# A change to a kernel

A Trainium2 kernel in Tile. Each change is traced through the code before it is run; then its result is given, and at the end why.

## The reference

~~~python
import numpy as np
import jax
import jax.numpy as jnp
def _softmax(x, axis=-1):
    return jax.nn.softmax(x, axis=axis)
def _gelu(x):
    return jax.nn.gelu(x, approximate=True)
def _silu(x):
    return jax.nn.silu(x)
def _sigmoid(x):
    return jax.nn.sigmoid(x)
def _layernorm(x, axis=-1, eps=1e-05):
    m = jnp.mean(x, axis=axis, keepdims=True)
    v = jnp.var(x, axis=axis, keepdims=True)
    return (x - m) / jnp.sqrt(v + eps)
def _scatter_add(tgt, idx, src, axis=0):
    return tgt.at[idx].add(src)
def _segment_sum(src, seg, n):
    return jax.ops.segment_sum(src, seg, n)
kernel_name = 'mk_xattn_ffn_d1_seqx_r4_2a1544'
def setup_inputs(seed: int=0):
    np.random.seed(seed)
    _w = jnp.asarray
    def _rec_inputs():
        import jax
        import jax.numpy as jnp
        _rk = jax.random.key(seed)
        x = 7.22e-05 + 1 * jax.random.normal(jax.random.fold_in(_rk, 1), (16, 100, 512), jnp.float32)
        _lenS = 100 - jax.random.randint(jax.random.fold_in(_rk, 7), (16,), 0, max(1, 100 // 4) + 1, jnp.int32)
        _lenS2 = 361 - jax.random.randint(jax.random.fold_in(_rk, 8), (16,), 0, max(1, 361 // 4) + 1, jnp.int32)
        _ctx_2048P = jax.random.normal(jax.random.fold_in(_rk, 11), (16, 16, 512), jnp.float32)
        _ctx_2048c = jax.random.dirichlet(jax.random.fold_in(_rk, 511), 0.3 * jnp.ones((16,), jnp.float32), (16, 361))
        _ctx_2048t = jnp.einsum('bsk,bkd->bsd', _ctx_2048c, _ctx_2048P)
        _ctx_2048t = _ctx_2048t * jax.lax.rsqrt(jnp.mean(jnp.square(_ctx_2048t)) + 1e-12) * 0.953939
        ctx_2048 = -0.000514642 + 1.00011 * (_ctx_2048t + 0.3 * jax.random.normal(jax.random.fold_in(_rk, 611), (16, 361, 512), jnp.float32))
        return (x, ctx_2048)
    x, ctx_2048 = _rec_inputs()
    def _L0_xattn_setup():
        import jax, jax.numpy as jnp
        import numpy as np
        D_MODEL = 512
        NUM_HEADS = 16
        HEAD_DIM = D_MODEL // NUM_HEADS
        def _fq_sym(x, axis):
            s = jnp.max(jnp.abs(x), axis=axis, keepdims=True) / 127.0
            s = jnp.maximum(s, 1e-08)
            q = jnp.clip(jnp.round(x / s), -127.0, 127.0) * s
            return x + jax.lax.stop_gradient(q - x)
        def _fq_unsigned(x, axis):
            s = jnp.max(x, axis=axis, keepdims=True) / 255.0
            s = jnp.maximum(s, 1e-08)
            q = jnp.clip(jnp.round(x / s), 0.0, 255.0) * s
            return x + jax.lax.stop_gradient(q - x)
        key = jax.random.key(seed)
        ks = jax.random.split(key, 8)
        B, N, M, C = (2, 512, 128, D_MODEL)
        return {'x': jax.random.normal(ks[0], (B, N, C), jnp.float32), 'cond': jax.random.normal(ks[1], (B, M, C), jnp.float32), 'Wq': jax.random.normal(ks[2], (C, C), jnp.float32) * 0.02, 'bq': jnp.zeros((C,), jnp.float32), 'Wkv': jax.random.normal(ks[3], (C, 2 * C), jnp.float32) * 0.02, 'bkv': jnp.zeros((2 * C,), jnp.float32), 'Wp': jax.random.normal(ks[4], (C, C), jnp.float32) * 0.02, 'bp': jnp.zeros((C,), jnp.float32)}
    _L0_xattn_all = _L0_xattn_setup()
    _L0_xattn_in = {k: v for k, v in _L0_xattn_all.items() if k in ('Wq', 'bq', 'Wkv', 'bkv', 'Wp', 'bp')}
    del _L0_xattn_all
    def _L0_ffn_setup():
        import jax, jax.numpy as jnp
        import numpy as np
        NORM_EPS = 1e-05
        def _quant_input(x):
            s = 127.0 / jnp.clip(jnp.max(jnp.abs(x), axis=-1, keepdims=True), 1e-05, None)
            return jnp.clip(jnp.round(x * s), -128.0, 127.0) / s
        def _rmsnorm(x, w, eps):
            return x * jax.lax.rsqrt(jnp.mean(x * x, axis=-1, keepdims=True) + eps) * w
        key = jax.random.key(seed)
        k0, k1, k2 = jax.random.split(key, 3)
        dim, hidden = (512, 1408)
        x = jax.random.normal(k0, (4, 512, dim), dtype=jnp.float32)
        w13 = jax.random.normal(k1, (2 * hidden, dim), dtype=jnp.float32) * 0.02
        w2 = jax.random.normal(k2, (dim, hidden), dtype=jnp.float32) * 0.02
        norm_w = jnp.ones((hidden,), dtype=jnp.float32)
        return {'x': x, 'w13': w13, 'w2': w2, 'norm_w': norm_w}
    _L0_ffn_all = _L0_ffn_setup()
    _L0_ffn_in = {k: v for k, v in _L0_ffn_all.items() if k in ('w13', 'w2', 'norm_w')}
    del _L0_ffn_all
    return {'x': x, 'ctx_2048': ctx_2048, 'L0_xattn_Wq': _L0_xattn_in['Wq'], 'L0_xattn_bq': _L0_xattn_in['bq'], 'L0_xattn_Wkv': _L0_xattn_in['Wkv'], 'L0_xattn_bkv': _L0_xattn_in['bkv'], 'L0_xattn_Wp': _L0_xattn_in['Wp'], 'L0_xattn_bp': _L0_xattn_in['bp'], 'L0_ffn_w13': _L0_ffn_in['w13'], 'L0_ffn_w2': _L0_ffn_in['w2'], 'L0_ffn_norm_w': _L0_ffn_in['norm_w']}
def reference(x, ctx_2048, L0_xattn_Wq, L0_xattn_bq, L0_xattn_Wkv, L0_xattn_bkv, L0_xattn_Wp, L0_xattn_bp, L0_ffn_w13, L0_ffn_w2, L0_ffn_norm_w):
    import jax
    import jax.numpy as jnp
    def _L0_xattn_ref(x, cond, Wq, bq, Wkv, bkv, Wp, bp):
        import jax, jax.numpy as jnp
        import numpy as np
        D_MODEL = 512
        NUM_HEADS = 16
        HEAD_DIM = D_MODEL // NUM_HEADS
        def _fq_sym(x, axis):
            s = jnp.max(jnp.abs(x), axis=axis, keepdims=True) / 127.0
            s = jnp.maximum(s, 1e-08)
            q = jnp.clip(jnp.round(x / s), -127.0, 127.0) * s
            return x + jax.lax.stop_gradient(q - x)
        def _fq_unsigned(x, axis):
            s = jnp.max(x, axis=axis, keepdims=True) / 255.0
            s = jnp.maximum(s, 1e-08)
            q = jnp.clip(jnp.round(x / s), 0.0, 255.0) * s
            return x + jax.lax.stop_gradient(q - x)
        B, N, C = x.shape
        H, hd = (NUM_HEADS, HEAD_DIM)
        q = (x @ Wq + bq).reshape(1, B * N, H, hd)
        kv = (cond @ Wkv + bkv).reshape(1, -1, 2, H, hd)
        k, v = (kv[:, :, 0], kv[:, :, 1])
        scale = 1.0 / np.sqrt(hd).astype(np.float32)
        q = jnp.transpose(q * scale, (0, 2, 1, 3))
        k = jnp.transpose(k, (0, 2, 1, 3))
        v = jnp.transpose(v, (0, 2, 1, 3))
        q = _fq_sym(q, axis=-1)
        k = _fq_sym(k, axis=-1)
        v = _fq_sym(v, axis=2)
        attn = jnp.einsum('bhqd,bhkd->bhqk', q, k)
        attn = jax.nn.softmax(attn.astype(jnp.float32), axis=-1)
        attn = _fq_unsigned(attn, axis=-1)
        out = jnp.einsum('bhqk,bhkd->bhqd', attn, v)
        out = jnp.transpose(out, (0, 2, 1, 3)).reshape(B, N, C)
        return out @ Wp + bp
    def _L0_ffn_ref(x, w13, w2, norm_w):
        import jax, jax.numpy as jnp
        import numpy as np
        NORM_EPS = 1e-05
        def _quant_input(x):
            s = 127.0 / jnp.clip(jnp.max(jnp.abs(x), axis=-1, keepdims=True), 1e-05, None)
            return jnp.clip(jnp.round(x * s), -128.0, 127.0) / s
        def _rmsnorm(x, w, eps):
            return x * jax.lax.rsqrt(jnp.mean(x * x, axis=-1, keepdims=True) + eps) * w
        xq = _quant_input(x)
        x13 = jnp.einsum('bsd,fd->bsf', xq, w13)
        x1, x3 = jnp.split(x13, 2, axis=-1)
        gated = jnp.square(jax.nn.relu(x1)) * x3
        inner = _rmsnorm(gated, norm_w, NORM_EPS)
        iq = _quant_input(inner)
        out = jnp.einsum('bsh,dh->bsd', iq, w2)
        return out
    x = x + _L0_xattn_ref(_layernorm(x, axis=-1), ctx_2048, L0_xattn_Wq, L0_xattn_bq, L0_xattn_Wkv, L0_xattn_bkv, L0_xattn_Wp, L0_xattn_bp)
    x = x + _L0_ffn_ref(_layernorm(x, axis=-1), L0_ffn_w13, L0_ffn_w2, L0_ffn_norm_w)
    return x
_drawn_inputs = setup_inputs
def setup_inputs(seed=0):
    import zlib
    import numpy as np
    out = dict(_drawn_inputs(seed))
    spreads = {'L0_xattn_bq': (0.0, 2.0),
     'L0_xattn_bkv': (0.0, 0.1),
     'L0_xattn_bp': (0.0, 0.1),
     'L0_ffn_norm_w': (1.0, 0.2)}
    factors = {'L0_xattn_Wq': 3.69}
    for name, (base, spread) in spreads.items():
        noise = np.random.default_rng([zlib.crc32(name.encode()), seed]).standard_normal(out[name].shape)
        drawn = base * np.exp(spread * noise) if base else spread * noise
        out[name] = jnp.asarray(drawn.astype(out[name].dtype))
    for name, factor in factors.items():
        out[name] = (out[name] * factor).astype(out[name].dtype)
    return out
~~~

## The kernel

This version passes the check below. Parts that the changes do not touch are left out, as marked.

~~~python
import math
from contextlib import ExitStack
import concourse.bass as bass
import concourse.tile as tile
from concourse import mybir
from concourse.masks import make_identity
from concourse._compat import with_exitstack
F32 = mybir.dt.float32
F32R = mybir.dt.float32r
F16 = mybir.dt.float16
BF16 = mybir.dt.bfloat16
I8 = mybir.dt.int8
# ... lines 13 to 15 left out
AX = mybir.AxisListType
PSUM = bass.MemoryType.PSUM
DRAM = bass.MemoryType.DRAM
P = 128
C = 512
H = 16
HD = 32
NQ = 1600
NK = 5776
KB = 126
NB = 46
NKP = NB * KB
NT = 13
# ... lines 29 to 33 left out
LAG = 3
WHEN = {
    "context": -5.3, "high": -2.3, "low": -2.0, "max": 0.9, "keep": 1.3, "scale": 1.0, "inverse": 1.35,
    "round": 1.5, "values": 1.35, "split": 1.9, "turn": 7.8, "first": 9.3, "every": 3.2, "load": -7.1,
    "stats": -5.0, "root": -3.6, "apply": -1.9, "move": 0.15, "project": 1.6, "codes": 2.5, "store": 4.0,
    "finish": 1.6, "spread": 0.6, "divide": 0.9, "copy": 1.4, "last": 4.0,
# ... lines 40 to 43 left out
def xattn_ffn(ctx: ExitStack, tc: tile.TileContext, xin, ctxt, wq, bq, wkv, bkv, wp, bp, w13, w2, nw, out):
    nc = tc.nc
    qscale = 1.0 / math.sqrt(HD)
    dram = ctx.enter_context(tc.tile_pool(name="dram", bufs=1, space=DRAM))
    const = ctx.enter_context(tc.tile_pool(name="const", bufs=1))
# ... lines 49 to 59 left out
    with tc.tile_pool(name="mask", bufs=1) as mask:
# ... lines 61 to 75 left out
    def bias_parts(f, dst, p0=0):
# ... lines 77 to 79 left out
        nc.vector.tensor_scalar(f, f, m1, None, ALU.mult)
        nc.vector.scalar_tensor_tensor(dst, dst.bitcast(F32), m0, f, ALU.mult, ALU.add)
    def split(raw, hi, lo, eng):
        nc.scalar.copy(hi, raw)
        eng.tensor_tensor(lo, raw, hi.bitcast(F32), ALU.subtract)
    sv_all = const.tile([P, 4], F32, name="sv_all")
    og = const.tile([P, NT, 2 * HD], F32, name="og")
# ... lines 87 to 89 left out
    genp = gen.enter_context(tc.tile_pool(name="genp", bufs=1, side="right"))
    kb0 = genp.tile([P, NB * P // 2], F32, name="kb0")
    vraw = genp.tile([P, NB + 4, P], F32, name="vraw")
# ... lines 93 to 96 left out
    stack = [window.tile([P, 8, 3 * HD], BF16, name=f"stack{i}") for i in range(2)]
    qTs, kTs = [], []
    for i in range(2):
        qTs.append(window.tile([3 * HD, NQ], BF16, name=f"qT{i}"))
        kTs.append(window.tile([3 * HD, NKP], BF16, name=f"kT{i}"))
    att = ctx.enter_context(ExitStack())
    main = att.enter_context(tc.tile_pool(name="main", bufs=1))
    bkv_r = main.tile([P, 2 * P], F32R, name="bkv_r")
    qs = main.tile([P, NT, H], F32, name="qs")
    nqs = main.tile([P, NT, H], F32, name="nqs")
    qsp = main.tile([P, H // 2], F32, name="qsp")
    nqsp = main.tile([P, H // 2], F32, name="nqsp")
    usum = main.tile([P, 2, 50], F32, name="usum")
# ... lines 110 to 119 left out
    fin = {}
    exp_ = {}
    live = False
    def load(g, t):
        if g < H // G and t < NB:
            cbs[g, t] = genp.tile([P, 4, P], F32, name=f"cb_{g}_{t}", tag="cb", bufs=3)
            nc.scalar.dma_start(cbs[g, t], ctxt[:, t])
    def prefetch(g, i):
        if i < 4:
            if i == 0:
                wts_g[g] = genp.tile([P, 4, 2 * P], F32, name=f"wkv_{g}", tag="wkv", bufs=1)
# ... lines 131 to 133 left out
    def first_max(t):
        if t % 2 == 0:
            batch["am", 0, t // 2] = ring.tile([P, 2, G], F32, name=f"am_0_{t}", tag="am", bufs=3)
        nc.vector.tensor_reduce(
            batch["am", 0, t // 2][:, t % 2, :],
            batch["pp", 0, t][:, P:].rearrange("p (h d) -> p h d", d=HD),
            AX.X,
            ALU.max,
            apply_absolute_value=True,
        )
    def first_keep(t):
        pp = batch.pop(("pp", 0, t))
        k = NB + t % 4
        nc.scalar.copy(vraw[:, t : k + 1 : k - t, :], pp.rearrange("p (two c) -> p two c", two=2))
    def unit_pe(g, t, kb):
        if t == 0 and kb == 0:
            kint[g] = kints[g % 2]
            ks[g] = ring.tile([P, NB, G], F32, name=f"ks_{g}", tag="ks")
        if kb == 0 and t % 2 == 0:
            batch["pp", g] = psa.tile([P, 2, 2 * P], F32, name=f"pp_{g}_{t}", tag="pp")
        pp = batch["pp", g][:, t % 2, :]
        nc.tensor.matmul(pp, cbs[g, t][:, kb, :], wts_g[g][:, kb, :], start=(kb == 0), stop=False)
        if kb == 3:
            nc.tensor.matmul(
                pp,
                (ones_l if t == NB - 1 else ones_m)[32 * g : 32 * g + 2, :],
                bkv_r[32 * g : 32 * g + 2, :],
                start=False,
                stop=True,
            )
    def pair_max(g, u):
        batch["am", g, u] = ring.tile([P, 2, G], F32, name=f"am_{g}_{u}", tag="am", bufs=3)
        nc.vector.tensor_reduce(
            batch["am", g, u],
            batch["pp", g][:, :, P:].rearrange("p t (h d) -> p t h d", d=HD),
            AX.X,
            ALU.max,
            apply_absolute_value=True,
        )
    def pair_keep(g, u):
        pp = batch.pop(("pp", g))
        k = NB // 2 + u % 2
        nc.scalar.copy(
            vraw.rearrange("p (u t) c -> p u t c", t=2)[:, u : k + 1 : k - u],
            pp.rearrange("p t (two c) -> p two t c", two=2),
        )
    def keys_scale(g, u):
        (nc.gpsimd if live else nc.vector).tensor_scalar(
            ks[g][:, 2 * u : 2 * u + 2, :], batch.pop(("am", g, u)), 1.0 / 127.0, 1e-8, ALU.mult, ALU.max
        )
    def keys_inverse(g, u):
        batch["rs", g, u] = ring.tile([P, 2, G], F32, name=f"rs_{g}_{u}", tag="rs", bufs=3)
        nc.vector.reciprocal(batch["rs", g, u], ks[g][:, 2 * u : 2 * u + 2, :])
    def keys_round(g, u):
        k = NB + (2 * u) % 4
        kv = vraw[:, k : k + 2, :].rearrange("p t (h d) -> p (t h) d", d=HD)
        nc.gpsimd.tensor_tensor(
            kv,
            kv,
            batch.pop(("rs", g, u)).rearrange("p t h -> p (t h)").unsqueeze(2).broadcast_to([P, 2 * G, HD]),
            ALU.mult,
        )
# ... lines 196 to 208 stand in the diff
    def values_turn(g, pool):
        fin["pt"] = pool.tile([P, P], F32, name=f"vmt_{g}", tag="tr")
        nc.tensor.transpose(fin["pt"], fin["vm"], ident_f)
    def values_scale(g):
        vmx = genp.tile([P, 1], F32, name=f"vmx_{g}", tag="vmx", bufs=1)
        nc.vector.reduce_max(vmx, fin["pt"], axis=AX.X)
        nc.vector.tensor_scalar(sv_all[:, g : g + 1], vmx, 1.0 / 127.0, 1e-8, ALU.mult, ALU.max)
        fin["rsv"] = genp.tile([P, 1], F32, name=f"rsv_{g}", tag="rsv", bufs=1)
        nc.vector.reciprocal(fin["rsv"], sv_all[:, g : g + 1])
    def values_diag(g):
        fin["diag"] = genp.tile([P, P], F32, name=f"diag_{g}", tag="vm", bufs=1)
        nc.gpsimd.tensor_scalar(fin["diag"], ident_f, fin["rsv"], None, ALU.mult)
    def values_spread(g, pool):
        fin["pb"] = pool.tile([P, P], F32, name=f"rsvb_{g}", tag="tr")
        nc.tensor.matmul(fin["pb"], ones_f, fin["diag"], start=True, stop=True)
    def values_keep(g):
        fin["rsvb"] = genp.tile([P, P], F32, name=f"rsvs_{g}", tag="vp", bufs=1)
        nc.scalar.copy(fin["rsvb"], fin["pb"])
    def values_divide(g, t0, t1, c0=0, c1=P):
        v = vraw[:, t0:t1, c0:c1]
        by = fin["rsvb"][:, c0:c1].unsqueeze(1).broadcast_to([P, t1 - t0, c1 - c0])
        (nc.gpsimd if live else nc.vector).tensor_tensor(v, v, by, ALU.mult)
    def values_round(g, t0, t1, c0=0, c1=P):
        nc.scalar.copy(v8[:, t0:t1, c0:c1], vraw[:, t0:t1, c0:c1])
    def next_stack():
        exp_["n"] = exp_.get("n", 0) + 1
        return stack[exp_["n"] % 2]
    def keys_split(h, c0, parts=(0, 1, 2)):
        g, hh = divmod(h, G)
        n = min(8, NB - c0)
        if 0 in parts:
            if c0 == 0:
                kT[h] = kTs[h % 2]
            exp_["st", h, c0] = next_stack()
            exp_["kd", h, c0] = ring.tile([P, 8, HD], F32, name=f"kd_{h}_{c0}", tag="kd", bufs=1)
            ki = kint[g][:, c0 : c0 + n, hh * HD : (hh + 1) * HD]
            sc_ = ks[g][:, c0 : c0 + n, hh : hh + 1].broadcast_to([P, n, HD])
        kd = exp_["kd", h, c0][:, :n, :]
        st = [exp_["st", h, c0][:, :n, i * HD : (i + 1) * HD] for i in range(3)]
        if 0 in parts:
            nc.gpsimd.tensor_tensor(kd, ki, sc_, ALU.mult)
            nc.gpsimd.tensor_tensor(st[0], ki, sc_, ALU.mult)
        if 1 in parts:
            nc.gpsimd.tensor_tensor(st[1], kd, st[0], ALU.subtract)
            nc.gpsimd.tensor_tensor(kd, kd, st[0], ALU.subtract)
        if 2 in parts:
            nc.gpsimd.tensor_tensor(st[2], kd, st[1], ALU.subtract)
    def keys_turn(h, c0, pool):
        n = min(8, NB - c0)
        st = exp_.pop(("st", h, c0))
        pt = exp_["pt", h, c0] = pool.tile([3 * HD, 8, P], BF16, name=f"kt_{h}_{c0}", tag="tr")
        for b in range(n):
            nc.tensor.transpose(pt[:, b, :], st[:, b, :], ident_b)
    def keys_keep(h, c0):
        n = min(8, NB - c0)
        nc.scalar.copy(
            kT[h][:, c0 * KB : (c0 + n) * KB].rearrange("p (b k) -> p b k", k=KB), exp_.pop(("pt", h, c0))[:, :n, 2:]
        )
    def query_load(h, c0=0, c1=NQ):
        qT[h] = qTs[h % 2]
        for r in range(3):
            nc.scalar.dma_start(qT[h][r * HD : (r + 1) * HD, c0:c1], q_dram[h * HD : (h + 1) * HD, c0:c1])
    def values_copy(h, i):
        hh = h % G
        if i == 0:
            v16[h] = ring.tile([P, NB, HD], F16, name=f"v16_{h}", tag="v16")
        b0, b1 = (0, NB // 2) if i == 0 else (NB // 2, NB)
        nc.gpsimd.tensor_copy(v16[h][:, b0:b1, :], v8[:, b0:b1, hh * HD : (hh + 1) * HD])
    def values_sum(h, pool):
        ps = exp_["vs", h] = pool.tile([NB, HD], F32, name=f"vs_{h}", tag="tr")
        for d in range(HD):
            nc.tensor.matmul(ps[:, d : d + 1], v16[h][:, :, d], neg1, start=True, stop=True)
    def values_sum_keep(h):
        ps = exp_.pop(("vs", h))
        exp_["s32", h] = ring.tile([NB, HD], F32, name=f"s32_{h}", tag="s32", bufs=1)
        exp_["row0", h] = ring.tile([NB, HD], F16, name=f"row0_{h}", tag="row0", bufs=1)
        nc.scalar.copy(exp_["s32", h], ps)
        nc.scalar.copy(exp_["row0", h], exp_["s32", h])
        nc.scalar.dma_start(v16[h][0:1, :, :], exp_["row0", h])
    def values_rest(h):
        r = exp_["row1", h] = ring.tile([NB, HD], F16, name=f"row1_{h}", tag="row1", bufs=1)
        nc.gpsimd.tensor_tensor(r, exp_.pop(("s32", h)), exp_.pop(("row0", h)), ALU.subtract)
    def values_rest_keep(h):
        nc.scalar.dma_start(v16[h][1:2, :, :], exp_.pop(("row1", h)))
# ... lines 293 to 313 left out
    def piece_high(k):
        c, i, kb = order[k] if k < 24 else (3, 0, k - 24)
        nc.scalar.copy(last_w[c][0][:, i * 4 + kb, :], staging(k, (*CH, C)[c]))
# ... lines 317 to 323 left out
    with (
        tc.tile_pool(name="pro", bufs=2) as pro,
        tc.tile_pool(name="pps", bufs=1, space=PSUM) as pps,
        tc.manual_schedule(),
    ):
# ... lines 329 to 342 left out
        def context_high(t):
            raw = parts[f"cr_{t}"].rearrange("p (k c) -> p k c", c=P)
            parts["h", t] = pro.tile([P, 4, P], F32R, name=f"ch_{t}", tag="ch", bufs=3)
            nc.scalar.copy(parts["h", t], raw)
        def context_low(t):
            raw = parts.pop(f"cr_{t}").rearrange("p (k c) -> p k c", c=P)
            lo = parts["l", t] = pro.tile([P, 4, P], F32R, name=f"cl_{t}", tag="cl", bufs=3)
            (nc.vector if t % 3 else nc.gpsimd).tensor_tensor(lo, raw, parts["h", t].bitcast(F32), ALU.subtract)
        def first_unit(t):
            hi, lo = parts.pop(("h", t)), parts.pop(("l", t))
# ... lines 353 to 372 left out
        def norm_apply(t):
            mv, sd = pairs.pop(("mv", t)), pairs.pop(("sd", t))
            nc.vector.reciprocal(sd, sd)
            xn = pairs["xn", t]
            nc.vector.tensor_scalar(xn, xn, mv[:, 0:1], sd, ALU.subtract, ALU.mult)
        def query_transpose(t):
            pt = pps.tile([P, 4, P], F32, name=f"xnt_{t}", tag="xnt")
            xn = pairs.pop(("xn", t))
# ... lines 381 to 383 left out
        def query_move(t):
            pt = pairs.pop(("xT", t))
            xh = pairs["xh", t] = pro.tile([P, 4, P], F32R, name=f"xh_{t}", tag="xh")
            xl = pairs["xl", t] = pro.tile([P, 4, P], F32R, name=f"xl_{t}", tag="xl")
            nc.scalar.copy(xh, pt)
            nc.vector.tensor_tensor(xl, pt, xh.bitcast(F32), ALU.subtract)
        def query_project(t):
            xh, xl = pairs.pop(("xh", t)), pairs.pop(("xl", t))
# ... lines 392 to 396 left out
        def query_codes(t):
            pq = pairs.pop(("pq", t)).rearrange("p (h d) -> p h d", d=HD)
            am = pro.tile([P, H], F32, name=f"qam_{t}", tag="qam")
            nc.vector.tensor_reduce(am, pq, AX.X, ALU.max, apply_absolute_value=True)
            nc.vector.tensor_scalar(qs[:, t, :], am, qscale / 127.0, 1e-8, ALU.mult, ALU.max)
            nc.vector.tensor_scalar(nqs[:, t, :], qs[:, t, :], -1.0, None, ALU.mult)
            rq = pro.tile([P, H], F32, name=f"rq_{t}", tag="rq", bufs=1)
            nc.vector.reciprocal(rq, qs[:, t, :])
            nc.vector.tensor_scalar(rq, rq, qscale, None, ALU.mult)
            qi = pairs["qi", t] = pro.tile([P, C], I8, name=f"qi_{t}", tag="qi", bufs=1)
            nc.vector.tensor_tensor(
                qi.rearrange("p (h d) -> p h d", d=HD), pq, rq.unsqueeze(2).broadcast_to([P, H, HD]), ALU.mult
            )
        def query_store(t):
            q16 = pro.tile([P, C], BF16, name=f"q16_{t}", tag="q16", bufs=1)
            nc.scalar.copy(q16, pairs.pop(("qi", t)))
            q16T = pro.tile([P, 4, P], BF16, name=f"q16T_{t}", tag="q16T")
            nc.sync.dma_start_transpose(q16T, q16)
            nc.sync.dma_start(q_dram[:, t * P : (t + 1) * P].rearrange("(g c) t -> c g t", c=P), q16T)
        jobs = []
        def at(when, fn, *args):
            jobs.append((when, len(jobs), fn, args))
        for i in (0, 1):
            staged(f"wk_{i}", wkv[:, 0, 2 * i : 2 * i + 2, :].rearrange("p k c -> p (k c)"))
        for g in range(4):
            nc.scalar.dma_start(
                bkv_f[32 * g : 32 * g + 2, :], bkv[:, g * 2 * P : (g + 1) * 2 * P].broadcast_to([2, 2 * P])
            )
        kint[0] = kints[0]
        ks[0] = ring.tile([P, NB, G], F32, name="ks_0", tag="ks")
        def halve_weights(name, hi, lo, eng):
            raw = parts.pop(name)
            split(raw.rearrange("p (k c) -> p k c", c=hi.shape[-1]) if len(hi.shape) > 2 else raw, hi, lo, eng)
        for i in (0, 1):
            k = slice(2 * i, 2 * i + 2)
            at(-2.5, halve_weights, f"wk_{i}", wkh[:, k, :], wkl[:, k, :], nc.vector)
        for g in range(4):
            k = slice(32 * g, 32 * g + 2)
            at(-0.5 if g == 0 else 4 + g, bias_parts, bkv_f[k, :], bkv_r[k, :], 32 * g)
        for i in range(4):
            at(i + 0.5, staged, f"wq_{i}", wq[:, i, :])
            at(i + 2.5, halve_weights, f"wq_{i}", wqh[:, i, :], wql[:, i, :], nc.gpsimd)
        at(5.5, staged, "bq", bq.broadcast_to([2, C]), 2)
        at(8.0, lambda: bias_parts(parts.pop("bq")[0:2], bq_r))
        for t in range(NB):
            at(max(t + WHEN["context"], -3.0), context, t)
            at(max(t + WHEN["high"], -2.0), context_high, t)
            at(max(t + WHEN["low"], -2.0), context_low, t)
            at(t, first_unit, t)
            at(t + WHEN["max"], first_max, t)
            at(t + WHEN["keep"], first_keep, t)
            if t % 2:
                u = t // 2
                at(t + WHEN["scale"], keys_scale, 0, u)
                at(t + WHEN["inverse"], keys_inverse, 0, u)
# ... lines 452 to 458 stand in the diff
                at(t + WHEN["turn" if t < NB - 1 else "last"], keys_keep, 0, c0)
        for t in range(NT):
            n = WHEN["first"] + WHEN["every"] * t
            for name, fn in (
                ("load", norm_load),
                ("stats", norm_stats),
                ("root", norm_root),
                ("apply", norm_apply),
                ("move", query_move),
                ("project", query_project),
                ("codes", query_codes),
                ("store", query_store),
            ):
                at(max(n + WHEN[name], -2.0), fn, t)
            at(n, query_transpose, t)
        n = WHEN["first"] + WHEN["every"] * 7 + WHEN["store"] + 4
        at(n, query_load, 0, 0, 8 * P)
        for i in range(2):
            at(20 + 10 * i, nc.gpsimd.memset, codes[i], 1024.0)
        n = NB + WHEN["finish"] - 1
        at(n, values_turn, 0, pps)
        at(n, values_scale, 0)
        at(n, values_diag, 0)
        at(n + WHEN["spread"], values_spread, 0, pps)
        at(n + WHEN["spread"], values_keep, 0)
        for i in range(4):
            at(n + WHEN["divide"] + 0.3 * i, values_divide, 0, NB * i // 4, NB * (i + 1) // 4)
            at(n + WHEN["divide"] + 0.3 * i + 0.1, values_round, 0, NB * i // 4, NB * (i + 1) // 4)
        at(n + WHEN["copy"], values_copy, 0, 0)
        at(n + WHEN["copy"] + 0.6, values_copy, 0, 1)
        for i in range(4):
            at(NB - 5 + i, prefetch, 1, i)
        for job in sorted(jobs, key=lambda job: job[:2]):
            job[2](*job[3])
        pair = qs[:, NT - 1, :].rearrange("p (a two) -> p a two", two=2)
        nc.vector.tensor_copy(qsp[0:64, :], pair[0:64, :, 0])
        nc.vector.tensor_copy(qsp[64:P, :], pair[64:P, :, 1])
        nc.vector.tensor_scalar(nqsp, qsp, -1.0, None, ALU.mult)
    live = True
    late = att.enter_context(tc.tile_pool(name="late", bufs=1, reuse_waits="tile"))
    score = [late.tile([P, NKP], F32, name=f"score{i}") for i in range(2)]
    for s in score:
        nc.gpsimd.memset(s[:, NK:], -1e30)
    small = att.enter_context(tc.tile_pool(name="small", bufs=4))
    psa = ctx.enter_context(tc.tile_pool(name="psa", bufs=1, space=PSUM, reuse_waits="tile"))
    scores_ps = att.enter_context(ExitStack())
    sps = scores_ps.enter_context(tc.tile_pool(name="sps", bufs=1, space=PSUM, reuse_waits="tile"))
    with tc.manual_schedule():
        tiles = []
        for hp in range(H // 2):
# ... lines 509 to 511 left out
        plan = [{"pool": [], "turn": [], "pe": [], "dve": [], "act0": [], "act": []} for _ in range(NTI + 8)]
        def put(n, where, fn, *args, first=False):
            plan[n][where].insert(0 if first else len(plan[n][where]), lambda: fn(*args))
        def plan_keys(h, n, c0):
            put(n, "pool", keys_split, h, c0)
            put(n + 1, "turn", keys_turn, h, c0, psa)
            put(n + 1, "act0", keys_keep, h, c0)
        def plan_values(h, n0, n1):
            put(n0, "pool", values_copy, h, 0)
            put(n1, "pool", values_copy, h, 1)
            put(n1 + 1, "turn", values_sum, h, psa)
            put(n1 + 1, "act0", values_sum_keep, h)
            put(n1 + 2, "pool", values_rest, h)
            put(n1 + 2, "act", values_rest_keep, h)
# ... lines 526 to 535 left out
        def open_last():
# ... lines 537 to 544 left out
            last["og"] = pool.tile([P, NT, 2 * HD], F32, name="og7")
# ... lines 546 to 548 left out
        def weight_scale(kb):
            w = last["wp"][:, kb, :]
            nc.gpsimd.tensor_scalar(w, w, sv_all[:, kb : kb + 1], None, ALU.mult)
# ... lines 552 to 559 left out
        def part_keep(j):
            r = height[j]
            nc.scalar.copy(last["oT"][:, :, :r], last.pop("pt")[:, 0:3, :r])
        def part_project(j, i, kb):
# ... lines 564 to 566 left out
            c = slice(i * 2 * P, (i + 1) * 2 * P)
            a, b = (last["oT"][:, kb, :r], last["wp"][:, kb, c]) if kb < 3 else (ones_f[0:1, :r], last["bp"][:, c])
            nc.tensor.matmul(last["po"][:r, c], a, b, start=(kb == 0), stop=(kb == 3))
        def part_add(j):
            r = height[j]
            nc.vector.tensor_tensor(last["x"][:r], last.pop("po")[:r], last["x"][:r], ALU.add)
# ... lines 573 to 579 left out
        def keep_warm(h):
            busy = psa.tile([P, C], F32, name="warm", tag="pp")
            for _ in range(2):
                nc.tensor.matmul(busy, ident_b[0 : 3 * HD, :], kT[h][:, 0:C], start=True, stop=True)
# ... lines 584 to 599 left out
        def norm_weights():
            nc.scalar.dma_start(T["nw"], nw.broadcast_to([P, HID]))
        def tiny(t, r, i, n=1):
            return T["tiny"][:r, t % 2, i : i + n]
        def turn_ps(name, dtype, shape):
            T["turn"] = T.get("turn", 0) + 1
            if tail_ps and T["turn"] % 2:
# ... lines 607 to 612 left out
        def a_turn(t):
            r = height[t]
            pt = turn_ps(f"ott_{t}", F32, [P, P])
            for i, o in enumerate((og, last["og"])):
                if t < NT - 1:
                    nc.tensor.matmul(pt[64 * i : 64 * i + 64, :], o[:, t, :], ident_f, start=True, stop=True)
                else:
                    for j in (0, 1):
                        q = slice(j * 64, j * 64 + 64)
                        p0 = 64 * i + HD * j
                        nc.tensor.matmul(pt[p0 : p0 + HD, :r], o[q, t, 0:HD], ident_f[q, q], start=True, stop=True)
            nc.scalar.copy(last["oT"][:, t % 3, :r], pt[:, :r])
# ... lines 625 to 628 left out
        def a_norm(t):
            r = height[t]
            x1 = T["x1", t]
            nc.vector.tensor_tensor(x1[:r], T.pop(("po", t))[:r], x1[:r], ALU.add)
# ... lines 633 to 635 left out
        def a_codes(t):
# ... lines 637 to 640 left out
            nc.vector.tensor_reduce(top, xn[:r], AX.X, ALU.max, apply_absolute_value=True)
            nc.vector.tensor_scalar(am, top, 1e-5 * math.sqrt(1e-5), 1.0 / 127.0, ALU.max, ALU.mult)
            nc.vector.reciprocal(am, am)
            nc.vector.tensor_scalar(xn[:r], xn[:r], am, MAGIC, ALU.mult, ALU.add)
            nc.vector.tensor_scalar(T["hq"][:r], xn[:r], MAGIC, None, ALU.subtract)
            nc.scalar.activation(sd, var, AF.Sqrt, bias=eps_t[:r])
        def a_scale(t):
# ... lines 648 to 651 left out
            nc.vector.tensor_scalar(i1, top, sd, 1e-5, ALU.mult, ALU.max)
            nc.vector.tensor_scalar(i1, i1, 1.0 / 127.0, None, ALU.mult)
        def a_keep(t):
# ... lines 655 to 659 left out
            if t > 1:
                nc.scalar.copy(hT[:, :, :r], ph[:, :, :r])
            else:
                nc.vector.tensor_copy(hT, ph)
        def b_up(t, c):
# ... lines 665 to 667 left out
            p1 = tail_ps[0].tile([P, 512], F32, name=f"p1_{t}_{c}", tag="p1", bufs=2)
            p3 = tail_ps[0].tile([P, 512], F32, name=f"p3_{t}_{c}", tag="p3", bufs=2)
# ... lines 670 to 683 left out
            nc.gpsimd.tensor_tensor(rw[:r, :w], rl[:r, :w], T["nw"][:r, c0 : c0 + w], ALU.mult)
            T["c", t, c] = (p3, rl, rw)
        def b_gate(t, c):
# ... lines 687 to 690 left out
            p3, rl, rw = T.pop(("c", t, c))
            i1 = T["inv1"][:r, t : t + 1]
            nc.vector.scalar_tensor_tensor(rl[:r, :w], p3[:r, :w], i1, rl[:r, :w], ALU.mult, ALU.mult)
            nc.scalar.activation(rl[:r, :w], rl[:r, :w], AF.Square, accum_out=tiny(t, r, 10 + c))
            nc.vector.scalar_tensor_tensor(g, p3[:r, :w], i1, rw[:r, :w], ALU.mult, ALU.mult)
            nc.vector.tensor_reduce(tiny(t, r, 13 + c), g, AX.X, ALU.max, apply_absolute_value=True)
        def b_codes(t):
# ... lines 698 to 700 left out
            nc.vector.tensor_scalar(s1, tiny(t, r, 10), tiny(t, r, 11), tiny(t, r, 12), ALU.add, ALU.add)
# ... lines 702 to 704 left out
            nc.vector.tensor_scalar(inv2, top, rr, 1e-5, ALU.mult, ALU.max)
            nc.vector.tensor_scalar(inv2, inv2, 1.0 / 127.0, None, ALU.mult)
            nc.vector.reciprocal(s1, inv2)
            nc.vector.tensor_tensor(s1, s1, rr, ALU.mult)
            for f0, f1 in ((0, 768), (768, HID)):
                nc.vector.tensor_scalar(g[:r, f0:f1], g[:r, f0:f1], s1, MAGIC, ALU.mult, ALU.add)
                nc.vector.tensor_scalar(gq[:r, f0:f1], g[:r, f0:f1], MAGIC, None, ALU.subtract)
        def b_turn(t):
            r = height[t]
            gq, gT = T["gq"], T["gT"]
            for f0 in range(0, NF, 4):
                n = min(4, NF - f0)
                pg = turn_ps(f"pg_{t}_{f0}", BF16, [P, 4, P])
                for i in range(n):
                    nc.tensor.transpose(pg[:, i, :r], gq[:r, (f0 + i) * P : (f0 + i + 1) * P], ident_b[:r, :r])
                nc.scalar.copy(gT[:, f0 : f0 + n, :r], pg[:, :n, :r])
        def b_down(t):
            r = height[t]
            gT = T["gT"]
            py = T["py", t] = psa.tile([P, C], F32, name=f"py_{t}", tag="oacc")
# ... lines 725 to 729 left out
        def b_out(t):
            r = height[t]
            py, x1 = T.pop(("py", t)), T.pop(("x1", t))
            nc.vector.scalar_tensor_tensor(x1[:r], py[:r], tiny(t, r, 19), x1[:r], ALU.mult, ALU.add)
            nc.sync.dma_start(out[t * P : t * P + r, :], x1[:r])
        for g in range(H // G):
            base = g * 50
            h = g * G
            for hx, starts in zip(range(h + 1, min(h + 5, H)), KEYS):
                for i in range(6):
                    plan_keys(hx, base + starts[i], 8 * i)
            if g == 0:
                put(2, "act", query_load, h, 8 * P, NQ)
                put(1, "turn", values_sum, h, psa)
                put(1, "act0", values_sum_keep, h)
                put(2, "pool", values_rest, h, first=True)
                put(2, "act0", values_rest_keep, h)
            for hx, n0, n1, n2 in ((h + 1, 5, 4, 8), (h + 2, 18, 18, 20), (h + 3, 30, 30, 32), (h + 4, 43, 50, 50)):
                if hx < H:
                    put(base + n0, "act", query_load, hx)
                    plan_values(hx, base + n1, base + n2)
            if g + 1 == H // G:
                for kb in range(4):
                    put(base + 4, "act", weight_load, kb)
                    put(base + 6, "pool", weight_scale, kb)
                for j in range(NT):
                    n = base + 6 + 3 * j
                    put(n - 1, "act", part_load, j, True)
                    put(n + 1, "turn", part_turn, j)
                    put(n + 1, "act0", part_keep, j)
                    put(n + 1, "act", part_load, j, False)
                    for kb in range(4):
                        put(n + 2, "pe", part_project, j, 0, kb)
                        put(n + 3, "pe", part_project, j, 1, kb)
                    if len(plan[n + 1]["turn"]) == 1:
                        for kb in range(4):
                            put(n + 1, "pe", keep_busy, kb == 0, "tr")
                    put(n + 3, "dve", part_add, j)
                    put(n + 4, "act0", part_store, j)
                for k in range(8):
                    n = base + (38 + k // 2 if k < 6 else 42)
                    put(n, "act", piece_load, k)
                    put(n + 2, "act", piece_high, k)
                    put(n + 3, "pool", piece_low, k)
                for k in range(8, 15):
                    put(base + 41 + k // 2, "act", piece_load, k)
                put(base + 46, "act", open_tail)
                for n in range(base + 45, base + 50):
                    for kb in range(3 if n == base + 49 else 4):
                        put(n, "pe", keep_busy, kb == 0)
                put(base + 47, "act", norm_weights)
                put(base + 46, "act", a_load, 0)
                put(base + 46, "act", a_load, 1)
                put(base + 48, "act", piece_load, 15)
                put(base + 48, "turn", a_turn, 0)
                put(base + 49, "pe", a_project, 0)
                put(base + 49, "turn", a_turn, 1)
                break
            for u in range(NB // 2):
                plan_pair(g + 1, u, base + 2 * u)
            x = base + NB - 1
# ... lines 791 to 798 stand in the diff
            put(x + 3, "turn", values_spread, g + 1, psa)
            put(x + 3, "act0", values_keep, g + 1)
            put(x + 4, "pool", values_divide, g + 1, 0, NB, 0, HD)
            put(x + 4, "act", values_round, g + 1, 0, NB, 0, HD)
            for i in range(12):
                n = x + (6 + (i - 1) // (2 if g + 2 < H // G else 4) if i else 4)
                put(n, "pool", values_divide, g + 1, 4 * i, min(4 * i + 4, NB), HD, P)
                put(n, "act", values_round, g + 1, 4 * i, min(4 * i + 4, NB), HD, P)
            if g + 2 < H // G:
                for i in range(4):
                    put(x + 1 + i, "act", prefetch, g + 2, i)
        rTs = {}
        oacc = {}
        WINDOWS = (
            ((0, 0, 0), (1, 1, 8), (0, 1, 8), (0, 1, 16), (0, 1, 14)),
            ((0, 0, 0), (1, 0, 8), (0, 2, 8), (0, 1, 16), (0, 1, 14)),
        )
        def av(n, a, b):
            h, t = tiles[n]
            if t < NT - 1:
                if t == 0 and a == 0:
                    oacc[h] = psa.tile([P, NT, HD], F32, name=f"oacc_{h}", tag="oacc")
                for bl in range(a, b):
                    nc.tensor.matmul(
                        oacc[h][:, t, :],
                        rTs[n, bl // 23][:, bl % 23, :],
                        v16[h][:, bl, :],
                        start=(bl == 0),
                        stop=(bl == NB - 1),
                    )
            else:
                for i in (0, 1):
                    for bl in range(a, b):
                        nc.tensor.matmul(
                            oacc[h][i * 64 : (i + 1) * 64, t, :],
                            rTs[n, bl // 23][:, bl % 23, i * 64 : (i + 1) * 64],
                            v16[h + i][:, bl, :],
                            start=(bl == 0),
                            stop=(bl == NB - 1),
                        )
            if b == NB and (t == NT - 1 or (t == NT - 2 and h % 2 == 1)):
                evacuate(h, n, 0 if h < H - 1 else 10)
            elif b == NB and h == H - 1 and t in (5, 9):
                evacuate(h, n, 0 if t == 5 else 6)
        def evacuate(h, n, t0):
            i = h % 2
            to = og if h < H - 2 else last["og"]
# ... lines 846 to 865 stand in the diff
                o_dram[0 : 12 * P, c0 : c0 + 2 * HD].rearrange("(t p) c -> p t c", p=P), og[:, 0:12, :]
            )
            for j in (0, 1):
                nc.sync.dma_start(
                    o_dram[12 * P : NQ, c0 + j * HD : c0 + (j + 1) * HD], og[j * 64 : (j + 1) * 64, 12, 0:HD]
                )
        def exponentials(which, i):
            n, sc, cd, nb, s1 = which
            b0 = i * NB // 2
            b1 = b0 + NB // 2
            nc.scalar.activation(
                cd[:, b0:b1, :].bitcast(U8).rearrange("p b (k two) -> p b k two", two=2)[:, :, 2:, 0],
                sc[:, b0 * KB : b1 * KB].rearrange("p (b k) -> p b k", k=KB),
                AF.Exp,
                bias=nb,
                scale=s1,
                accum_out=usum[:, i, n % 50 : n % 50 + 1],
            )
            r = late.tile([P, NB // 2, P], F16, name=f"rT_{n}_{i}", tag="rT", bufs=4)
# ... lines 885 to 891 stand in the diff
            if n == NTI - 46:
                open_last()
            for fn in todo["pool"]:
                fn()
            h, t = tiles[n]
            sc = score[n % 2]
            cd = codes[n % 2]
            mx = small.tile([P, 5], F32, name=f"mx_{n}", tag="mx")
            col = 0
            quarters = list(todo["pe"])
            for c in range(5):
                w = CHUNKS[n % 2][c]
                which = (n + c) % 2
                sl = sps.tile([P, 1024 if which else 1536], F32, name=f"sl_{n}_{c}", tag=f"sl{which}")
                for x0 in range(0, w, 512):
                    x1 = min(w, x0 + 512)
                    if t < NT - 1:
                        nc.tensor.matmul(
                            sl[:, x0:x1],
                            qT[h][:, t * P : (t + 1) * P],
                            kT[h][:, col + x0 : col + x1],
                            start=True,
                            stop=True,
                        )
                    else:
                        for i in (0, 1):
                            nc.tensor.matmul(
                                sl[i * 64 : (i + 1) * 64, x0:x1],
                                qT[h + i][:, t * P : NQ],
                                kT[h + i][:, col + x0 : col + x1],
                                start=True,
                                stop=True,
                            )
                nc.vector.tensor_scalar(
                    sc[:, col : col + w], sl[:, :w], 1.0, None, ALU.mult, ALU.max, accum_out=mx[:, c : c + 1]
                )
                col += w
                turn, units, blocks = WINDOWS[n % 2][c]
                if turn:
                    for fn in todo["turn"]:
                        fn()
                    for fn in todo["act0"]:
                        fn()
# ... lines 935 to 942 stand in the diff
                if c == 0 and n >= LAG:
                    ready.append((n - LAG, 0))
                while blocks and ready:
                    m, b0 = ready.pop(0)
                    b1 = min(NB, b0 + blocks)
                    av(m, b0, b1)
                    blocks -= b1 - b0
                    if b1 < NB:
                        ready.insert(0, (m, b1))
                if c == 3:
                    m1 = small.tile([P, 1], F32, name=f"m1_{n}", tag="m1")
                    nc.gpsimd.tensor_scalar(m1, mx[:, 0:1], mx[:, 1:2], mx[:, 2:3], ALU.max, ALU.max)
            for fn in todo["dve"]:
                fn()
            for fn in todo["act"]:
                fn()
            s1 = qs[:, t, h : h + 1] if t < NT - 1 else qsp[:, h // 2 : h // 2 + 1]
            s2 = nqs[:, t, h : h + 1] if t < NT - 1 else nqsp[:, h // 2 : h // 2 + 1]
            m2 = small.tile([P, 1], F32, name=f"m2_{n}", tag="m2")
            nb = small.tile([P, 1], F32, name=f"nb_{n}", tag="nb")
            nc.gpsimd.tensor_scalar(m2, mx[:, 3:4], mx[:, 4:5], m1, ALU.max, ALU.max)
            nc.gpsimd.tensor_scalar(nb, m2, s2, LN255, ALU.mult, ALU.add)
            pend = (n, sc, cd, nb, s1)
            exponentials(pend, 0)
        def parts(k0, k1):
            for k in range(k0, k1):
                piece_high(k)
                piece_low(k, nc.vector if k % 2 else nc.gpsimd)
                for after in range(k + 1, 35):
                    if k >= 11 and slot(after) == slot(k):
                        piece_load(after, nc.sync)
                        break
        scores_ps.close()
        tail_ps.append(ctx.enter_context(tc.tile_pool(name="tps", bufs=1, space=PSUM, reuse_waits="tile")))
        exponentials(pend, 1)
        piece_load(16, nc.sync)
        a_norm(0)
        a_codes(0)
        av(NTI - 3, 0, NB)
        a_project(1)
        for i in range(3):
            keep_busy(i == 0, "tr")
        a_keep(0)
        a_norm(1)
        a_codes(1)
        a_scale(0)
        b_up(0, 0)
        a_keep(1)
# ... lines 991 to 998 left out
        for c in (1, 2):
            last_w[c] = [wts.tile([P, 8, CH[c]], F32R, name=f"w13{p}_{c}") for p in "hl"]
# ... lines 1001 to 1108 left out
def kernel(**inputs):
# ... lines 1110 to 1113 left out
    for i, a in enumerate(_layout(inputs)):
        arrays[f"in_{i}"] = a
        args.append(nc.dram_tensor(f"in_{i}", a.shape, mybir.dt.from_np(a.dtype), kind="ExternalInput").ap())
    args.append(nc.dram_tensor("out_0", (NQ, C), F32, kind="ExternalOutput").ap())
# ... lines 1118 to 1121 left out
~~~

## The check

Each version is built for the chip and then run in the instruction-level simulator with its race detector on. The run must end, and the outputs must be finite and agree with the reference within bounds. A version can fail by a data race, a semaphore race, a deadlock, NaN or inf, wrong values, a read of memory that it has not written, or a refusal by the build. The simulator fills memory that was never written with NaN and refuses most reads of bytes that still belong to an earlier tile. Tile gives a tile its slot at its first write; tiles of one tag take their slots in the order in which the code first writes them, while other ready work may be reordered; a deadlock over slots is found when the kernel is built.

## Change 1, to the kernel above

~~~diff
--- before.py
+++ after.py
@@ -196,13 +196,12 @@
         mb = magic.unsqueeze(1).broadcast_to([P, 2, P])
         nc.gpsimd.tensor_tensor(vraw[:, k : k + 2, :], vraw[:, k : k + 2, :], mb, ALU.add)
         nc.gpsimd.tensor_tensor(kint[g][:, 2 * u : 2 * u + 2, :], vraw[:, k : k + 2, :], mb, ALU.subtract)
-    def values_max(g, t0):
-        t1 = min(t0 + (4 if live else 8), NB)
-        if t0 == 0:
+    def values_max(g, t0, t1, c0=0, c1=P):
+        if t0 == 0 and c0 == 0:
             fin["vm"] = genp.tile([P, P], F32, name=f"vm_{g}", tag="vm", bufs=1)
-        vm = fin["vm"] if t0 == 0 else genp.tile([P, P], F32, name=f"vp_{g}_{t0}", tag="vp", bufs=1)
+        vm = fin["vm"][:, c0:c1] if t0 == 0 else genp.tile([P, P], F32, name=f"vp_{g}_{t0}", tag="vp", bufs=1)
         nc.vector.tensor_reduce(
-            vm, vraw[:, t0:t1, :].rearrange("p t c -> p c t"), AX.X, ALU.max, apply_absolute_value=True
+            vm, vraw[:, t0:t1, c0:c1].rearrange("p t c -> p c t"), AX.X, ALU.max, apply_absolute_value=True
         )
         if t0:
             nc.vector.tensor_tensor(fin["vm"], fin["vm"], vm, ALU.max)
@@ -452,7 +451,7 @@
                 at(t + WHEN["round"], keys_round, 0, u)
             if t % 8 == 7 or t == NB - 1:
                 c0 = t // 8 * 8
-                at(t + WHEN["values"], values_max, 0, c0)
+                at(t + WHEN["values"], values_max, 0, c0, t + 1)
                 for i in range(3):
                     at(t + WHEN["split"] + (i if t < NB - 1 else 0.5 * i), keys_split, 0, c0, (i,))
                 at(t + WHEN["turn" if t < NB - 1 else "last"], keys_turn, 0, c0, pps)
@@ -791,8 +790,10 @@
             for n in range(x + 1, base + 50):
                 for _ in range(4):
                     put(n, "pe", keep_warm, h + 3)
-            for i in range(12):
-                put(base + (42 if i == 9 else min(NB, 4 * i + 4)), "dve", values_max, g + 1, 4 * i)
+            for i in range(8):
+                put(base + 30 + 12 * i // 7, "dve", values_max, g + 1, 0, 30, 16 * i, 16 * i + 16)
+            put(base + 43, "dve", values_max, g + 1, 30, 38)
+            put(base + 46, "dve", values_max, g + 1, 38, NB)
             put(x + 2, "turn", values_turn, g + 1, psa)
             put(x + 2, "dve", values_scale, g + 1)
             put(x + 3, "pool", values_diag, g + 1, first=True)
@@ -846,20 +847,29 @@
             n1 = n % 50 + 1
             t1 = tiles[n][1] + 1
             k = t1 - t0
+            c = slice(i * HD, (i + 1) * HD)
             ru = small.tile([P, 13], F32, name=f"ru_{h}_{t0}", tag="ru")
-            nc.vector.tensor_tensor(ru[:, :k], usum[:, 0, n1 - k : n1], usum[:, 1, n1 - k : n1], ALU.add)
+            late = h >= H - 4
+            (nc.vector if late else nc.gpsimd).tensor_tensor(
+                ru[:, :k], usum[:, 0, n1 - k : n1], usum[:, 1, n1 - k : n1], ALU.add
+            )
             nc.vector.reciprocal(ru[:, :k], ru[:, :k])
+            if not late:
+                nc.scalar.copy(to[:, t0:t1, c], oacc[h][:, t0:t1, :])
+                by = ru[:, :k].unsqueeze(2).broadcast_to([P, k, HD])
+                put(n + 1, "pool", nc.gpsimd.tensor_tensor, to[:, t0:t1, c], to[:, t0:t1, c], by, ALU.mult)
+                if i:
+                    put(n + 3, "turn", store, h - 1, to)
+                return
             m = min(k, 12)
             nc.vector.tensor_tensor(
-                to[:, t0 : t0 + m, i * HD : (i + 1) * HD],
+                to[:, t0 : t0 + m, c],
                 oacc[h][:, t0 : t0 + m, :],
                 ru[:, 0:m].unsqueeze(2).broadcast_to([P, m, HD]),
                 ALU.mult,
             )
             if i == 0:
                 nc.vector.tensor_scalar(to[:, 12, 0:HD], oacc[h][:, 12, :], ru[:, 12:13], None, ALU.mult)
-            elif h < H - 4:
-                leave.append((h - 1, og))
         def store(h, og):
             c0 = h * HD
             nc.sync.dma_start(
@@ -885,7 +895,6 @@
             rTs[n, i] = r
             nc.sync.dma_start_transpose(r, cd[:, b0:b1, :].rearrange("p b k -> p (b k)"))
         pend = None
-        leave = []
         ready = []
         for n in range(NTI):
             todo = plan[n]
@@ -935,8 +944,6 @@
                     if pend is not None:
                         exponentials(pend, 1)
                         pend = None
-                    while leave:
-                        store(*leave.pop())
                 for _ in range(units):
                     if quarters:
                         quarters.pop(0)()
~~~

### Trace

1. The hunks.
- `values_max`: takes `t1`, `c0`, `c1`. With `t0 == 0` it writes a column slice of `fin["vm"]` (tag `vm`, bufs 1), otherwise a `vp` tile (bufs 1). It reads `vraw[:, t0:t1, c0:c1]`.
- Prologue call: passes `t1 = t + 1`.
- Main plan: twelve calls become eight column slices over blocks 0:30, then blocks 30:38 and 38:46.
- `evacuate`: for `h < 12` the add into `ru` moves to GpSimd, ScalarE copies `oacc[h]` (PSUM tag `oacc`) into `og`, and a GpSimd multiply and `store` are put into `plan[n + 1]` and `plan[n + 3]`. Tag `ru` lies in `small`, bufs 4.
- `leave` and its `while` loop are removed.

2. Prologue call. At t = 7, c0 = 0: old t1 = min(8, 46) = 8, new 8. At t = 39, c0 = 32: 40 both. At t = 45, c0 = 40: old min(48, 46) = 46, new 46. With the defaults `fin["vm"][:, 0:128]` is the whole tile, so the accesses are identical.

3. Coverage of `vm` in the main plan. Steps are base + 30 + 12i // 7 = 30, 31, 33, 35, 36, 38, 40, 42. Columns run 0:16 up to 112:128. The tile is allocated at i = 0 only (`t0 == 0 and c0 == 0`). All 128 columns are written by base+42, and the first whole read, `tensor_tensor(fin["vm"], fin["vm"], vm, ALU.max)`, comes at base+43. Blocks 0:30, 30:38 and 38:46 cover NB = 46. Output [128, 16] matches input [128, 16, 30] reduced on X.

4. Is `vraw` written before each read? `plan_pair` is left out, so the step of `pair_keep` is not printed. The removed line bounds it: call i read blocks 4i:4i+4 at base+4i+4, apart from i = 9 at base+42 and i = 11 at base+46.
- i = 7 read 28:32 at base+32, which holds pairs 14 and 15. Pair 15 is planned at base+30, so its keep is traced by the "dve" slot of its step + 2. With the same offset pair 14 (blocks 28, 29; planned at base+28) is kept by the "dve" slot of base+30, which is the first new read.
- Blocks 30:38 at base+43: old calls had 36:40 by base+42.
- Blocks 38:46 at base+46: pair 22 is planned at base+44, and the old i = 11 read 44:46 at base+46.
Each new read has its writer earlier in trace order, given one offset for all pairs.

5. Is `vraw` still being used by the previous group? `values_divide` for group g runs at x+4 up to x+6+10//2 = x+11, which is step base+6 of the next group. The reads start at base+30, and blocks 0:30 have by then been rewritten by the new keeps.

6. Slots `vm` and `vp`. `vm_g` is first written at base+30 and not base+4, so it lives for a shorter time. `values_turn` at x+2 = base+47 follows the last max at base+46. `diag` takes the `vm` slot at base+48. Tag `vp` runs `vp_30`, `vp_38`, `rsvs`; the previous `rsvs` was last read by base+6. No tile waits for a slot held by a later instruction.

7. When is `evacuate` called? `ready.append((n - LAG, 0))` happens at c = 0, and the blocks per step are 0+8+8+16+14 = 46, so `av(m)` ends at c = 4 of loop step m+3. Inside `evacuate`, `n` is m. Lines 509 to 511 are left out; `base = g * 50` gives 25 tiles per head pair, 12 + 12 + 1.

8. Does `put(n + 1, "pool", ...)` still run? `plan[n]["pool"]` is consumed at the top of loop step n (`for fn in todo["pool"]`). If `n` is the tile index m while the loop stands at m+3, then `plan[m+1]` was consumed two steps earlier. The call is `av(m, b0, b1)`, then `evacuate(h, n, ...)` with `n` as the parameter of `av`, and `def evacuate(h, n, t0)` binds it. So `n` = m and the running step is m+3. The multiply is appended to `plan[m+1]["pool"]` and is never called.

9. Check of step 8 against the name `put`. The diff line reads `put(n + 1, "pool", ...)` with no `LAG` term, and `n1 = n % 50 + 1` indexes `usum` by the tile number, as `exponentials` writes `usum[:, i, n % 50]`. This confirms that `n` is the tile index. Example: the last tile of pair 0 is at most m = 24; it is evacuated in step 27 and its multiply goes to `plan[25]`.

10. Does `put(n + 3, "turn", store, h - 1, to)` run? It goes to `plan[m+3]["turn"]`, the current step. In both rows of `WINDOWS` the turn flag is set at c = 1 only: `(1, 1, 8)` and `(1, 0, 8)`. `evacuate` runs at c = 4 if `av` ends in step m+3.
- The order in a step: c = 0 appends with blocks 0; c = 1 does 0:8, c = 2 8:16, c = 3 16:32, c = 4 32:46.
- So b == NB is reached at c = 4, after `for fn in todo["turn"]` has finished at c = 1.
The appended `store` is never called either. The `leave` loop, its only other caller in the printed lines, is removed.

11. Consequence for `o_dram`. Odd h = 1, 3, ..., 11 used to store columns (h-1)·32 onward, 64 each: columns 0:384 in all. No printed line writes them now. The readers, `part_load` and `part_turn`, are left out. `part_keep` copies three blocks `[:, 0:3, :r]` and `part_project` uses `kb < 3`, which is 3 × 128 = 384 columns, the heads 0 to 11; `put(n - 1, "act", part_load, j, True)` runs in the last group from base+5 = 155. Heads 12 to 15 come from `og` and `last["og"]` in `a_turn`. So the loads for the projection take bytes that only `store` wrote.

12. Earlier faults in the new path.
- GpSimd add: `usum` and `ru` are SBUF fp32, which is legal.
- ScalarE copy from PSUM fp32 to SBUF is legal. Even h: t1 = 13, all 13 tiles on 128 partitions, tile 12 written by both halves `i * 64`. Odd h: t1 = 12.
- `ru` is written and read by `reciprocal` only, so its slot is released.
- The local name `late` shadows the pool only inside `evacuate`, which allocates from `small`.
- `og` is overwritten by each pair with no reader between; one ScalarE queue, tracked by Tile.
None of these stops the build or the run.

13. Weighing. The `values_max` changes close. The certain fault, independent of schedule, is that neither deferred action is traced: columns 0:384 of `o_dram` stay unwritten and are then loaded for the output projection. The simulator fills such memory with NaN, so the load either is reported as a read of unwritten memory or carries NaN into the transpose and matmul. The read itself comes first, and the DRAM tile has had no write at all by any printed line. The forecast is a failure by a read of memory never written, with NaN on the way as the next most likely report.

Verdict before the run: it reads memory that it has not written, or goes out of bounds (chance of passing: 4 in 100).

### Result

The version produced NaN or inf.

~~~text
NonfiniteError: o_dram_60 has 49152 nan elements, 100%
~~~

## Trying a fix

Steps 8, 10 and 11 found it: the 49152 NaN elements, 100%, equal 128 × 384, one row block of the `o_dram` columns that `store` never wrote. Both deferred puts need `LAG` added, because the tile index trails the running step by three.

~~~diff
--- before.py
+++ after.py
@@ -858,7 +858,7 @@
                 nc.scalar.copy(to[:, t0:t1, c], oacc[h][:, t0:t1, :])
                 by = ru[:, :k].unsqueeze(2).broadcast_to([P, k, HD])
-                put(n + 1, "pool", nc.gpsimd.tensor_tensor, to[:, t0:t1, c], to[:, t0:t1, c], by, ALU.mult)
+                put(n + LAG + 1, "pool", nc.gpsimd.tensor_tensor, to[:, t0:t1, c], to[:, t0:t1, c], by, ALU.mult)
                 if i:
-                    put(n + 3, "turn", store, h - 1, to)
+                    put(n + LAG + 3, "turn", store, h - 1, to)
                 return
             m = min(k, 12)
~~~

Head 11 ends with tile 149, evacuated in step 152. Its multiply runs in step 153 and its store in the turn slot of step 155, before that step's act slot traces the first `part_load`. The next pair overwrites `og` ten steps after each store, and `ru` has four buffers. The left-out tile order and `plan_pair` leave some risk, as does a value fault that the NaN hid. Chance of passing: 88 in 100.

The patched version passed the check.

The run confirms that `LAG` in both puts brings the multiply and the `store` back, and it was not made on a chip. The patch cures the fault and gives up no part of the change. The `values_max` hunks passed only together with it, so neither is proven alone. The steps in the forecast rest on the left-out tile order, and no other printed line needs mending.

## Why change 1 failed

The rule comes from the code: an action put into a plan list that is already consumed never runs. Before the change no such put was needed: `evacuate` multiplied at once, and `leave` carried the `store` to c = 1 of the next step, after that step's turn and act0 lists, whatever tile index `evacuate` had. A chip would be harmed too (not run): the projection would take whatever those DRAM bytes hold, without the attention output of twelve heads.

The trace in hindsight. Steps 8, 10 and 11 decided it, and they hold. The forecast in step 13 and the verdict named the wrong kind of failure: the load is reported as NaN, which step 13 had ranked second, behind a read of unwritten memory. Step 4 rested on the left-out `plan_pair`, step 7 on the left-out tile list, and step 11 on the left-out `part_load`; the size in the message fits step 11. The patched version keeps the `values_max` plan and the moved multiply, and its pass is consistent with steps 2 to 6.

To carry over. When a change defers work with `put` from inside a function called with a lagged index, work out the running loop step and the point in it at which each plan list is consumed. Then check that every removed caller, here of `store`, has a replacement that is still traced.
